# A change to a kernel

A Trainium2 kernel in raw Bass for eight cores. Each change is traced through the code before it is run; then its result is given, and at the end why.

## The inputs

From the reference program:

~~~python
kernel_name = 'mk_seq_postln_d1_jaxref_1024_dd55cb'
def setup_inputs(seed: int = 0):
    np.random.seed(seed)
    _w = jnp.asarray
    def _L0_attn_setup():
        import jax, jax.numpy as jnp
        import numpy as np
        B, S, HID = (2, 2048, 1024)
        NH, NKV, D = (16, 4, 64)
        SCALE = 1.0 / np.sqrt(D).astype(np.float32)
        SOFTCAP = 30.0
        WINDOW = 1024
        NEG = -1e+30
        key = jax.random.key(seed)
        kx, kq, kk, kv, ko = jax.random.split(key, 5)
        std = 0.02
        return {'x': jax.random.normal(kx, (B, S, HID), jnp.float32), 'Wq': jax.random.normal(kq, (NH * D, HID), jnp.float32) * std, 'Wk': jax.random.normal(kk, (NKV * D, HID), jnp.float32) * std, 'Wv': jax.random.normal(kv, (NKV * D, HID), jnp.float32) * std, 'Wo': jax.random.normal(ko, (HID, NH * D), jnp.float32) * std}
    _L0_attn_in = _L0_attn_setup()
    def _L0_ffn_setup():
        import jax, jax.numpy as jnp
        import numpy as np
        EPS = 1e-05
        def _quantize(W):
            gamma = jnp.mean(jnp.abs(W))
            return jnp.clip(jnp.round(W / (gamma + EPS)), -1.0, 1.0)
        key = jax.random.key(seed)
        k_x, k_w1, k_b1, k_w2, k_b2 = jax.random.split(key, 5)
        n_embd = 1024
        d_ff = 4 * n_embd
        B, S = (4, 4096)
        bound1 = 1.0 / np.sqrt(n_embd)
        bound2 = 1.0 / np.sqrt(d_ff)
        x = jax.random.normal(k_x, (B, S, n_embd), dtype=jnp.float32)
        W1 = jax.random.uniform(k_w1, (d_ff, n_embd), jnp.float32, -bound1, bound1)
        b1 = jax.random.uniform(k_b1, (d_ff,), jnp.float32, -bound1, bound1)
        W2 = jax.random.uniform(k_w2, (n_embd, d_ff), jnp.float32, -bound2, bound2)
        b2 = jax.random.uniform(k_b2, (n_embd,), jnp.float32, -bound2, bound2)
        return {'x': x, 'W1': W1, 'b1': b1, 'W2': W2, 'b2': b2}
    _L0_ffn_in = _L0_ffn_setup()
    _d = {
        "L0_attn_x": _L0_attn_in["x"],
        "L0_attn_Wq": _L0_attn_in["Wq"],
        "L0_attn_Wk": _L0_attn_in["Wk"],
        "L0_attn_Wv": _L0_attn_in["Wv"],
        "L0_attn_Wo": _L0_attn_in["Wo"],
        "L0_ffn_W1": _L0_ffn_in["W1"],
        "L0_ffn_b1": _L0_ffn_in["b1"],
        "L0_ffn_W2": _L0_ffn_in["W2"],
        "L0_ffn_b2": _L0_ffn_in["b2"],
    }
    _x0 = _d["L0_attn_x"]
    _d["L0_attn_x"] = jax.random.normal(jax.random.fold_in(jax.random.key(seed), 1), (4, 4096, 1024), dtype=_x0.dtype)
    del _x0
    return _d
~~~

## The kernel

This version passes the check below. Parts that the changes do not touch are left out, as marked.

~~~python
import numpy as np
import ml_dtypes
from contextlib import ExitStack
import concourse.bass as bass
import concourse.mybir as mybir
from concourse.bass_utils import run_bass_kernel_spmd
F32 = mybir.dt.float32
BF16 = mybir.dt.bfloat16
FP8 = mybir.dt.float8e4
I16 = mybir.dt.int16
AF = mybir.ActivationFunctionType
ALU = mybir.AluOpType
AX = mybir.AxisListType
NEG = -1.0e30
ROUND = 12582912.0
B, S, DM = 4, 4096, 1024
NH, NKV, HD = 16, 4, 64
WINDOW = 1024
QTOK = 2048
CTX = 3072
DCH = DM // 128
NCB = CTX // 512
NBLK = QTOK // 512
NREL = 9
CTXCH = CTX // 128
DFF = 4096
NFC = DFF // 128
EPS = 1e-5
QCNT = float(DM * DFF)
NUNIT = 32
NTILE = NUNIT * NREL
NCHUNK = NTILE // 3
NSLOT = 129
NRING = 6
NPASS = 64
def spread(slots, first, per, items):
    for n, item in enumerate(items):
        slots[first + int(n / per)].append(item)
def f1_items(k):
    return [("f1", k, fc) for fc in range(NFC)]
def f2_items(k, lo, hi):
    return [("f2", k, dc * 4 + q) for dc in range(lo, hi) for q in range(4)]
def wo_items(k):
    return [("wo", k, hc) for hc in range(DCH)]
def k_item(cb, p):
    return ("k", cb, p)
def v_items(cb):
    return [("v", cb, 0), ("v", cb, 1)]
def q_items(cb, half):
    return [("q", cb, half * 4 + j) for j in range(4)]
# ... lines 51 to 54 left out
PROLOGUE = (q_items(2, 0) + [("k", 0, 0), ("s", 0, 0), ("s", 1, 0)] + v_items(0)
            + [("s", 2, 0), ("s", 3, 0), ("k", 1, 0), ("s", 4, 0)])
SQRT_OF = {("st1", 0): 0, ("st1", 1): 1, ("st2", 0): 2, ("st1", 2): 3, ("st2", 1): 4,
           ("st1", 3): 5, ("st2", 2): 6, ("st2", 3): 7}
def plan():
    fill = [[] for _ in range(NSLOT)]
    spread(fill, 0, 2, [k_item(2, 0)] + v_items(1) + v_items(2))
    spread(fill, 3, 1.67,
           [k_item(0, 1), k_item(1, 1), k_item(2, 1)] + q_items(2, 1)
           + [k_item(3, 0)] + v_items(3) + q_items(3, 0) + [k_item(3, 1)] + q_items(3, 1)
           + [k_item(4, 0)] + v_items(4) + q_items(4, 0) + [k_item(4, 1)]
           + [k_item(5, 0)] + v_items(5) + q_items(5, 0) + [k_item(5, 1)])
    fill[15].append(("gam", 0, 0))
    spread(fill, 24, 2,
           q_items(4, 1)[:2] + wo_items(0) + q_items(4, 1)[2:]
           + [("st1", 0, 0), ("st1", 0, 1)] + q_items(5, 1))
    spread(fill, 34, 2, f1_items(0))
    fill[46].append(("gam", 1, 0))
    first = f2_items(0, 0, 1)
    for dc in range(1, 4):
        first += wo_items(1)[3 * dc - 3:3 * dc] + f2_items(0, dc, dc + 1)
    first += f2_items(0, 4, 5) + [("st1", 1, 0), ("st1", 1, 1)] + f2_items(0, 5, 8)
    spread(fill, 50, 2.2, first)
    spread(fill, 69, 3.3,
           f1_items(1)[:6] + [("st2", 0, 0), ("st2", 0, 1)] + f1_items(1)[6:]
           + f2_items(1, 0, 1) + wo_items(2) + f2_items(1, 1, 4)
           + [("st1", 2, 0), ("st1", 2, 1)] + f2_items(1, 4, 8))
    late = (f1_items(2)[:6] + [("st2", 1, 0), ("st2", 1, 1)] + f1_items(2)[6:]
            + f2_items(2, 0, 1) + wo_items(3) + f2_items(2, 1, 4)
            + [("st1", 3, 0), ("st1", 3, 1)] + f2_items(2, 4, 8)
            + f1_items(3)[:6] + [("st2", 2, 0), ("st2", 2, 1)] + f1_items(3)[6:]
            + f2_items(3, 0, 8) + [("st2", 3, 0), ("st2", 3, 1)])
    spread(fill, 92, 4, late)
    where = {item: c for c in range(NSLOT) for item in fill[c]}
    aux = [[] for _ in range(NSLOT)]
    spread(aux, 2, 2.5, [("gamma", i, 0) for i in range(32)])
    aux[15].append(("thr", 0, 0))
    spread(aux, 16, 2.2, [("quant", i, 0) for i in range(26)])
    spread(aux, 33, 2, [("quant", i, 0) for i in range(26, 32)])
    spread(aux, 19, 1.5, [("gamma", i, 0) for i in range(32, 41)])
    spread(aux, 34, 2, [("gamma", i, 0) for i in range(41, NPASS)])
    aux[46].append(("thr", 1, 0))
    spread(aux, 46, 2.3, [("quant", i, 0) for i in range(32, NPASS)])
    sqrt_at = {}
    for k in range(NBLK):
        spread(aux, where[("wo", k, DCH - 1)], 4, [("cast1", k, dc) for dc in range(DCH)])
        c = where[("st1", k, 1)] + (1 if k < 3 else 0)
        sqrt_at[c] = SQRT_OF[("st1", k)]
        spread(aux, c + 1, 4, [("norm1", k, dc) for dc in range(DCH)])
        c = where[("st2", k, 1)] + (1 if k < 3 else 0)
        sqrt_at[c] = SQRT_OF[("st2", k)]
        aux[c + (1 if k < 3 else 0)].append(("rstd2", k, 0))
    return fill, aux, sqrt_at
FILL, AUX, SQRT_AT = plan()
WHERE = {item: c for c in range(NSLOT) for item in FILL[c]}
AUX_AT = {task: c for c in range(NSLOT) for task in AUX[c]}
def group_table():
    groups, scalar_n, vector_n = {}, 0, 0
    order = [(item, "v") for item in PROLOGUE if item[0] != "s"]
    for c in range(NSLOT):
        for pos, item in enumerate(FILL[c]):
            order.append((item, "s" if item[0] == "f1" and pos in (0, 2) else "v"))
    n = 0
    for item, who in order:
        if item[0] == "f2" and item[2] % 4:
# ... lines 120 to 129 left out
GROUP = group_table()
BY_INDEX = {v[0]: v for v in GROUP.values()}
# ... lines 132 to 134 left out
        for kind, k, j in FILL[c]:
# ... lines 136 to 146 left out
            last[tiles[key]] = GROUP[(kind, k, j)][0]
    return tiles, last
TILES, TILE_LAST = tile_table()
def sync_order():
    at = {GROUP[item][0]: c for item, c in WHERE.items()}
    free = max(WHERE[("k", 5, 1)], WHERE[("q", 5, 3)]) + 1
    loads = []
    for i in range(NPASS):
        loads.append((AUX_AT[("gamma", i - 4, 0)] if i >= 4 else -1, "gamma", i, 0))
    for (kind, k, t), m in TILES.items():
        key = at[TILE_LAST[m - NRING]] if m >= NRING else free
        if k == 0 and kind != "wo":
            key = max(key, AUX_AT[("quant", (0 if kind == "f1" else 32) + 2 * t + 1, 0)])
        loads.append((key, kind, k, t))
    loads.append((8, "x", 0, 0))
    loads.append((AUX_AT[("gamma", NPASS - 1, 0)] + 1, "x", 1, 0))
    loads.append((WHERE[("wo", 2, 0)] - 2, "x", 2, 0))
    loads.append((WHERE[("wo", 3, 0)] - 2, "x", 3, 0))
    return sorted(loads, key=lambda load: load[0])
SEMS = ("consts", "lds", "vrl", "bl", "gwk", "gwv", "gwq0", "gwq1", "xb0", "xb1", "xb2", "xb3", "wos",
        "qin0", "qin1", "qin2", "qin3", "q1red", "gpart", "thr", "vch",
        "qld0", "qld1", "qld2", "qm", "q2cmp", "qout0", "qout1",
        "score", "tanh", "expd", "pv", "normd", "g", "ga", "gd",
        "w0", "w1", "w2", "w3", "w4", "w5", "xl0", "xl1",
        "cast1", "cast2", "var", "sqd", "rs1", "rs2", "x2b", "gch", "ln2o", "ln2v", "ost0", "ost1", "ost3")
def build_nc():
    nc = bass.Bass("TRN2", target_bir_lowering=False)
    xP = nc.dram_tensor("xP", [NCB, 128, DCH * 512], F32, kind="ExternalInput").ap()
    wqP = nc.dram_tensor("wqP", [2, 128, DCH * 512], F32, kind="ExternalInput").ap()
    wkP = nc.dram_tensor("wkP", [128, DCH * 256], F32, kind="ExternalInput").ap()
    wvP = nc.dram_tensor("wvP", [128, DCH * 256], F32, kind="ExternalInput").ap()
    woP = nc.dram_tensor("woP", [DCH, 128, DCH * 128], F32, kind="ExternalInput").ap()
    w1P = nc.dram_tensor("w1P", [32, 128, 1024], F32, kind="ExternalInput").ap()
    w2P = nc.dram_tensor("w2P", [32, 128, 1024], F32, kind="ExternalInput").ap()
    b1c = nc.dram_tensor("b1c", [128, NFC], F32, kind="ExternalInput").ap()
    b2c = nc.dram_tensor("b2c", [128, DCH], F32, kind="ExternalInput").ap()
    trimask = nc.dram_tensor("trimask", [128, 1024], BF16, kind="ExternalInput").ap()
    identin = nc.dram_tensor("identin", [128, 128], BF16, kind="ExternalInput").ap()
    validrep = nc.dram_tensor("validrep", [128, CTXCH * 64], BF16, kind="ExternalInput").ap()
    outP = nc.dram_tensor("outP", [NBLK, 128, DCH * 512], F32, kind="ExternalOutput").ap()
    wob = nc.dram_tensor("wob", [DCH, 128, DCH * 128], BF16).ap()
    w1q = nc.dram_tensor("w1q", [16, 128, 2048], FP8).ap()
    w2q = nc.dram_tensor("w2q", [16, 128, 2048], FP8).ap()
    es = ExitStack()
    with es:
        sem = {name: es.enter_context(nc.semaphore(name)) for name in SEMS}
        sb = lambda name, shape, dt: es.enter_context(nc.sbuf_tensor(name, shape, dt))
        ps = lambda name, shape: es.enter_context(nc.psum_tensor(name, shape, F32))
        tri_sb = sb("tri_sb", [128, 1024], BF16)
        id_sb = sb("id_sb", [128, 128], BF16)
        b1_sb = sb("b1_sb", [128, NFC], F32)
        b2_sb = sb("b2_sb", [128, DCH], F32)
# ... lines 199 to 201 left out
        gpart = sb("gpart", [128, 32], F32)
        gsum = sb("gsum", [128, 2], F32)
        inv = sb("inv", [128, 2], F32)
        cm30 = sb("cm30", [128, 1], F32)
        KT = sb("KT", [128, 2 * CTX], BF16)
        Vv = sb("Vv", [128, CTXCH * 256], BF16)
        vrep = sb("vrep", [128, CTXCH * 64], BF16)
        QT = sb("QT", [128, NBLK * DCH * 512], BF16)
# ... lines 210 to 214 left out
        mean1 = sb("mean1", [128, 512], F32)
        rstd1 = sb("rstd1", [128, 512], F32)
        mean2 = sb("mean2", [128, 512], F32)
        rstd2 = sb("rstd2", [128, 512], F32)
        var_sb = sb("var_sb", [128, 512], F32)
        sig_sb = sb("sig_sb", [128, 512], F32)
        qld = [sb(f"qld{i}", [128, 1024], F32) for i in range(3)]
        qint = [q[:].bitcast(I16).rearrange("p (n two) -> p n two", two=2)[:, :, 0] for q in qld]
        qout = [sb(f"qout{i}", [128, 1024], FP8) for i in range(2)]
        with ExitStack() as early:
            sbe = lambda name, shape, dt: early.enter_context(nc.sbuf_tensor(name, shape, dt))
            qin = [sbe(f"qin{i}", [128, 1024], F32) for i in range(4)]
# ... lines 227 to 241 left out
        x2 = [x2a, x2b_t]
# ... lines 243 to 248 left out
        def g_done(item):
            return GROUP[item][0] + 1
        def weight(tile, fc_or_dc):
            return ring8[TILES[tile] % NRING][:, fc_or_dc * 128:(fc_or_dc + 1) * 128]
        def p_sync(sync):
            def load_tile(kind, k, t):
# ... lines 255 to 263 left out
                else:
                    item = t if kind == "f1" else 16 + t
                    if k == 0:
                        sync.wait_ge(sem["qout0"], 16 * (item + 1))
                        sync.wait_ge(sem["qout1"], 16 * (item + 1))
                    dst, src = ring8[m % NRING][:, :], (w1q if kind == "f1" else w2q)[t]
                sync.dma_start(dst, src).then_inc(sem[f"w{m % NRING}"], 16)
            def x_load(k):
                if k >= 2:
                    sync.wait_ge(sem[f"ost{k % 2}"], 16 * (k // 2))
                if k == 1:
                    sync.wait_ge(sem["q1red"], NPASS)
                sync.dma_start(x2[k % 2][:, :], xP[k + 2]).then_inc(sem[f"xl{k % 2}"], 16)
            def gamma_load(i):
                if i >= 4:
                    sync.wait_ge(sem["q1red"], i - 3)
                src = w1P[i] if i < 32 else w2P[i - 32]
                sync.dma_start(qin[i % 4][:, :], src).then_inc(sem[f"qin{i % 4}"], 16)
            sync.dma_start(id_sb[:, :], identin).then_inc(sem["lds"], 16)
            sync.dma_start(tri_sb[:, :], trimask).then_inc(sem["lds"], 16)
            sync.wait_ge(sem["gwk"], 16)
            sync.dma_start(vrep[:, :], validrep).then_inc(sem["vrl"], 16)
            sync.wait_ge(sem["gwv"], 16)
            sync.dma_start(b1_sb[:, :], b1c).then_inc(sem["bl"], 16)
            sync.dma_start(b2_sb[:, :], b2c).then_inc(sem["bl"], 16)
            sync.wait_ge(sem["xb2"], 16)
            for _, kind, a, b in sync_order():
                if kind == "gamma":
                    gamma_load(a)
                elif kind == "x":
                    x_load(a)
                else:
                    load_tile(kind, a, b)
# ... lines 297 to 303 left out
        def p_gpsimd(gpsimd):
            ch = [0]
            def chain(ins):
                ins.then_inc(sem["gch"], 1)
                ch[0] += 1
                gpsimd.wait_ge(sem["gch"], ch[0])
            def xb_load(cb):
                buf, count = xbuf_of[cb]
                if cb == 4:
                    gpsimd.wait_ge(sem["g"], g_done(("k", 0, 1)))
                elif cb == 5:
                    gpsimd.wait_ge(sem["g"], g_done(("k", 1, 1)))
                gpsimd.dma_start(xb[buf][:, :], xP[cb]).then_inc(sem[f"xb{buf}"], 16)
            gpsimd.dma_start(wq_h[0][:, :], wqP[0]).then_inc(sem["gwq0"], 16)
            xb_load(2)
            gpsimd.dma_start(wk_bf[:, :], wkP).then_inc(sem["gwk"], 16)
            xb_load(0)
            gpsimd.dma_start(wv_bf[:, :], wvP).then_inc(sem["gwv"], 16)
            xb_load(1)
            gpsimd.dma_start(wq_h[1][:, :], wqP[1]).then_inc(sem["gwq1"], 16)
            for cb in (3, 4, 5):
                xb_load(cb)
            for hc in range(DCH):
                gpsimd.dma_start(wob[hc], woP[hc]).then_inc(sem["wos"], 16)
            def quant_load(i):
                src = w1P[i] if i < 32 else w2P[i - 32]
                gpsimd.dma_start(qld[i % 3][:, :], src).then_inc(sem[f"qld{i % 3}"], 16)
            def quant_store(i):
                dst = (w1q if i < 32 else w2q)[(i % 32) // 2][:, (i % 2) * 1024:(i % 2 + 1) * 1024]
                gpsimd.dma_start(dst, qout[i % 2][:, :]).then_inc(sem[f"qout{i % 2}"], 16)
            gpsimd.wait_ge(sem["q1red"], 24)
            for i in range(3):
                quant_load(i)
            for i in range(NPASS):
                w = i // 32
                if i % 32 == 0:
                    gpsimd.wait_ge(sem["thr"], w + 1)
                gpsimd.wait_ge(sem[f"qld{i % 3}"], 16 * (i // 3 + 1))
                gpsimd.tensor_scalar(qld[i % 3][:, :], qld[i % 3][:, :], inv[:, w:w + 1], ROUND,
                                     ALU.mult, ALU.add).then_inc(sem["qm"], 1)
                if i >= 1:
                    gpsimd.wait_ge(sem["q2cmp"], i)
                    quant_store(i - 1)
                    if i + 2 < NPASS:
                        quant_load(i + 2)
            gpsimd.wait_ge(sem["q2cmp"], NPASS)
            quant_store(NPASS - 1)
            def ln2_out(k):
                gpsimd.wait_ge(sem["rs2"], k + 1)
                xk = x2[k % 2]
                for dc in range(DCH if k < 3 else 4):
                    c = slice(dc * 512, (dc + 1) * 512)
                    chain(gpsimd.tensor_tensor(xk[:, c], xk[:, c], mean2[:, :], ALU.subtract))
                    gpsimd.tensor_tensor(xk[:, c], xk[:, c], rstd2[:, :], ALU.mult
                                         ).then_inc(sem["ln2o"], 1)
                    if k == 3:
                        gpsimd.wait_ge(sem["ln2o"], k * DCH + dc + 1)
                        gpsimd.dma_start(outP[k][:, c], xk[:, c]).then_inc(sem["ost1"], 16)
                if k < 3:
                    gpsimd.wait_ge(sem["ln2o"], (k + 1) * DCH)
                    gpsimd.dma_start(outP[k], xk[:, :]).then_inc(sem[f"ost{k % 2}"], 16)
            for k in range(NBLK):
                ln2_out(k)
        def p_tensor(tensor):
            def bank(item):
                n = GROUP[item][0]
                if n >= 2:
                    _, who, count = BY_INDEX[n - 2]
                    tensor.wait_ge(sem["ga" if who == "s" else "gd"], count)
                return gps[n % 2]
            def evacuated(item):
                _, who, count = GROUP[item]
                tensor.wait_ge(sem["ga" if who == "s" else "gd"], count)
# ... lines 377 to 380 left out
            def tile_in(tile):
                m = TILES[tile]
                tensor.wait_ge(sem[f"w{m % NRING}"], 16 * (m // NRING + 1))
# ... lines 384 to 394 left out
                tensor.wait_ge(sem["gwv"], 16)
# ... lines 396 to 415 left out
                tile_in(("wo", k, hc))
# ... lines 417 to 430 left out
                s = sem["cast1" if kind == "st1" else "cast2"]
# ... lines 432 to 439 left out
            def ffn1(k, fc):
                tile = ("f1", k, fc // 2)
                tile_in(tile)
                if fc == 0:
                    tensor.wait_ge(sem["x2b"], DCH * (k + 1))
                out = bank(("f1", k, fc))
                for dc in range(DCH):
                    mm = tensor.matmul(out[:, :], weight(tile, (fc % 2) * 8 + dc), QT_r[:, k, dc, :],
                                       start=(dc == 0), stop=(dc == DCH - 1))
                mm.then_inc(sem["g"], 1)
            def ffn2(k, j):
# ... lines 451 to 508 left out
            def pv(c):
# ... lines 510 to 514 left out
                P = Pst[c % 2]
# ... lines 516 to 557 left out
        def p_scalar(scalar):
            def relu(it):
                _, k, fc = it
                n = GROUP[it][0]
                scalar.wait_ge(sem["g"], n + 1)
                scalar.activation(hT[:, fc * 512:(fc + 1) * 512], gps[n % 2][:, :], AF.Relu,
                                  bias=b1_sb[:, fc:fc + 1], scale=1.0).then_inc(sem["ga"], 1)
            def sigma(n):
                scalar.wait_ge(sem["var"], n + 1)
                if n >= 1:
                    scalar.wait_ge(sem["rs1"], sum(1 for key, m in SQRT_OF.items() if m < n and key[0] == "st1"))
                    scalar.wait_ge(sem["rs2"], sum(1 for key, m in SQRT_OF.items() if m < n and key[0] == "st2"))
                scalar.activation(sig_sb[:, :], var_sb[:, :], AF.Sqrt).then_inc(sem["sqd"], 1)
            def tanh(T):
                scalar.wait_ge(sem["score"], T + 1)
                if T % 3 == 0 and T >= 3:
                    scalar.wait_ge(sem["expd"], T // 3)
                scalar.activation(Tst[:, (T % 3) * 1024:(T % 3 + 1) * 1024], spsP[T % 2][:, :],
                                  AF.Tanh, scale=1.0 / 240.0).then_inc(sem["tanh"], 1)
            scalar.wait_ge(sem["consts"], 1)
            scalar.wait_ge(sem["bl"], 16 * 2)
            for c in range(NSLOT):
                if c < NCHUNK:
                    for T in range(3 * c, 3 * c + 3):
                        tanh(T)
                if c >= 1 and len(FILL[c - 1]) > 2 and FILL[c - 1][2][0] == "f1":
                    relu(FILL[c - 1][2])
                if c < NCHUNK:
                    scalar.wait_ge(sem["tanh"], 3 * c + 3)
                    if c >= 2:
                        scalar.wait_ge(sem["pv"], c - 1)
                    scalar.activation(Pst[c % 2][:, :], Tst[:, :], AF.Exp, bias=cm30[:, :],
                                      scale=30.0).then_inc(sem["expd"], 1)
                if FILL[c] and FILL[c][0][0] == "f1":
                    relu(FILL[c][0])
                if c in SQRT_AT:
                    sigma(SQRT_AT[c])
        def p_vector(vector):
            ch = [0]
            def chain(ins):
                ins.then_inc(sem["vch"], 1)
                ch[0] += 1
                vector.wait_ge(sem["vch"], ch[0])
# ... lines 601 to 612 left out
            def gamma_reduce(i):
                vector.wait_ge(sem[f"qin{i % 4}"], 16 * (i // 4 + 1))
                vector.tensor_reduce(
                    qred[:, (i % 32) * 8:(i % 32) * 8 + 8], qin[i % 4][:].rearrange("p (a x) -> p a x", a=8),
                    AX.X, ALU.add, apply_absolute_value=True).then_inc(sem["q1red"], 1)
            def gamma_parts(w):
                vector.wait_ge(sem["q1red"], 32 * (w + 1))
                vector.tensor_reduce(
                    gpart[:, w * 16:(w + 1) * 16],
                    qred[:, :].rearrange("p (a x) -> p a x", a=16),
                    AX.X, ALU.add).then_inc(sem["gpart"], 1)
            def thresholds(w):
                chain(vector.tensor_scalar(gsum[:, w:w + 1], gsum[:, w:w + 1], 1.0 / QCNT, EPS,
                                           ALU.mult, ALU.add))
                vector.reciprocal(inv[:, w:w + 1], gsum[:, w:w + 1]).then_inc(sem["thr"], 1)
            def quantize(i):
                vector.wait_ge(sem["qm"], i + 1)
                if i >= 2:
                    vector.wait_ge(sem[f"qout{i % 2}"], 16 * (i // 2))
                vector.tensor_scalar(qout[i % 2][:, :], qint[i % 3], 1.0, -1.0, ALU.min, ALU.max,
                                     saturate=False).then_inc(sem["q2cmp"], 1)
            def cast1(k, dc):
                xk = x2[k % 2]
                c = slice(dc * 512, (dc + 1) * 512)
                if dc == 0:
                    vector.wait_ge(sem["gd"], GROUP[("wo", k, DCH - 1)][2])
                chain(vector.tensor_copy(QT_r[:, k, dc, :], xk[:, c]))
                vector.tensor_tensor(sq1[:, c], QT_r[:, k, dc, :], QT_r[:, k, dc, :], ALU.mult
                                     ).then_inc(sem["cast1"], 1)
            def cast2(k, dc):
                xk = x2[k % 2]
                c = slice(dc * 512, (dc + 1) * 512)
                vector.wait_ge(sem["gd"], GROUP[("f2", k, dc * 4)][2])
                chain(vector.tensor_copy(QT_r[:, k, dc, :], xk[:, c]))
                vector.tensor_tensor(sq2[:, c], QT_r[:, k, dc, :], QT_r[:, k, dc, :], ALU.mult
                                     ).then_inc(sem["cast2"], 1)
            def norm1(k, dc):
                xk = x2[k % 2]
                c = slice(dc * 512, (dc + 1) * 512)
                if dc == 0:
                    vector.wait_ge(sem["sqd"], SQRT_OF[("st1", k)] + 1)
                    vector.reciprocal(rstd1[:, :], sig_sb[:, :]).then_inc(sem["rs1"], 1)
                chain(vector.tensor_tensor(xk[:, c], xk[:, c], mean1[:, :], ALU.subtract))
                if dc == 0:
                    vector.wait_ge(sem["rs1"], k + 1)
                chain(vector.tensor_tensor(xk[:, c], xk[:, c], rstd1[:, :], ALU.mult))
                vector.tensor_copy(QT_r[:, k, dc, :], xk[:, c]).then_inc(sem["x2b"], 1)
            def rstd_2(k):
                vector.wait_ge(sem["sqd"], SQRT_OF[("st2", k)] + 1)
                vector.reciprocal(rstd2[:, :], sig_sb[:, :]).then_inc(sem["rs2"], 1)
                if k < 3:
                    return
                vector.wait_ge(sem["rs2"], k + 1)
# ... lines 666 to 671 left out
            def evacuate(it):
                kind, k, j = it
                n = GROUP[it][0]
                src = gps[n % 2]
                if kind == "f2" and j % 4 != 3:
                    return
                vector.wait_ge(sem["g"], n + 1)
                if kind == "k":
                    vector.tensor_copy(KT[:, j * CTX + k * 512: j * CTX + k * 512 + 512], src[:, :]
                                       ).then_inc(sem["gd"], 1)
                elif kind == "v":
                    vector.tensor_copy(Vv[:, (k * 4 + 2 * j) * 256: (k * 4 + 2 * j) * 256 + 512],
                                       src[:, :]).then_inc(sem["gd"], 1)
                elif kind == "q":
                    vector.tensor_copy(QT_r[:, k - 2, j, :], src[:, :]).then_inc(sem["gd"], 1)
                elif kind == "wo":
                    if j == 0:
                        vector.wait_ge(sem[f"xl{k % 2}"], 16 * (k // 2 + 1))
                    xs = x2[k % 2][:, j * 512:(j + 1) * 512]
                    vector.tensor_tensor(xs, src[:, :], xs, ALU.add).then_inc(sem["gd"], 1)
                elif kind == "gam":
                    vector.tensor_reduce(
                        gsum[:, k:k + 1], src[:, 0:16], AX.X, ALU.add).then_inc(sem["gd"], 1)
                    vector.wait_ge(sem["gd"], GROUP[it][2])
                elif kind == "f1":
                    vector.tensor_scalar(hT[:, j * 512:(j + 1) * 512], src[:, :],
                                         b1_sb[:, j:j + 1], 0.0, ALU.add, ALU.max
                                         ).then_inc(sem["gd"], 1)
                elif kind == "f2":
                    dc = j // 4
                    xs = x2[k % 2][:, dc * 512:(dc + 1) * 512]
                    vector.scalar_tensor_tensor(xs, src[:, :], b2_sb[:, dc:dc + 1], xs,
                                                ALU.add, ALU.add).then_inc(sem["gd"], 1)
                    cast2(k, dc)
                else:
                    mean = mean1 if kind == "st1" else mean2
                    if j == 0:
                        if kind == "st2" and k >= 1:
                            vector.wait_ge(sem["ln2o"], DCH * k)
                        vector.tensor_single_scalar(mean[:, :], src[:, :], 1.0 / DM, ALU.mult
                                                    ).then_inc(sem["gd"], 1)
                        vector.wait_ge(sem["gd"], GROUP[it][2])
                    else:
                        m = SQRT_OF[(kind, k)]
                        if m >= 1:
                            vector.wait_ge(sem["sqd"], m)
                        chain(vector.tensor_tensor(var_sb[:, :], mean[:, :], mean[:, :], ALU.mult))
                        vector.scalar_tensor_tensor(var_sb[:, :], src[:, :], 1.0 / DM, var_sb[:, :],
                                                    ALU.mult, ALU.subtract).then_inc(sem["gd"], 1)
                        vector.wait_ge(sem["gd"], GROUP[it][2])
                        vector.tensor_scalar(var_sb[:, :], var_sb[:, :], 0.0, EPS, ALU.max, ALU.add
                                             ).then_inc(sem["var"], 1)
            def side_work(task):
                kind, k, j = task
                if kind == "gamma":
                    gamma_reduce(k)
                elif kind == "thr":
                    thresholds(k)
                elif kind == "quant":
                    quantize(k)
                elif kind == "cast1":
                    cast1(k, j)
                elif kind == "norm1":
                    norm1(k, j)
                else:
                    rstd_2(k)
# ... lines 738 to 740 left out
            for it in PROLOGUE:
                if it[0] != "s":
                    evacuate(it)
            vector.wait_ge(sem["bl"], 16 * 2)
            for c in range(NSLOT):
                for w in range(2):
                    if ("gam", w, 0) in FILL[c]:
                        gamma_parts(w)
                tasks = list(AUX[c])
                evac = [it for it in FILL[c][:2] if GROUP[it][1] == "v"]
                if c % 3 and tasks and evac and tasks[0][0] in ("gamma", "quant"):
                    side_work(tasks.pop(0))
                for n, it in enumerate(evac):
                    evacuate(it)
                    if n == 0 and len(evac) == 2 and tasks and tasks[0][0] in ("gamma", "quant"):
                        side_work(tasks.pop(0))
                if c % 3 == 2 and c < NCHUNK:
                    normalize(c // 3)
                for it in FILL[c][2:]:
                    if GROUP[it][1] == "v":
                        evacuate(it)
                for task in tasks:
                    side_work(task)
        with nc.Block() as blk:
            blk.sync(p_sync)
# ... lines 766 to 770 left out
_NC = None
def _get_nc():
    global _NC
    if _NC is None:
        _NC = build_nc()
    return _NC
def _rows(a, lead):
    return a.reshape(lead, 128, -1).transpose(1, 0, 2)
def _host_inputs(inputs):
# ... lines 780 to 783 left out
    wo = np.asarray(inputs["L0_attn_Wo"], dtype=np.float32)
# ... lines 785 to 798 left out
    w1P = np.ascontiguousarray(
        w1.T.reshape(DCH, 128, NFC, 128).transpose(2, 1, 0, 3).reshape(32, 128, 1024))
    w2P = np.ascontiguousarray(
        w2.T.reshape(4, 8, 128, DCH, 128).transpose(3, 0, 2, 1, 4).reshape(32, 128, 1024))
    b1c = np.ascontiguousarray(b1.reshape(NFC, 128).T)
    b2c = np.ascontiguousarray(b2.reshape(DCH, 128).T)
# ... lines 805 to 808 left out
    trim = np.ascontiguousarray(
        np.concatenate([np.tile(m0, (1, 4)), np.tile(m8, (1, 4))],
# ... lines 811 to 818 left out
        xc = np.zeros((CTX, DM), dtype=np.float32)
# ... lines 820 to 845 left out
~~~

## The check

Each version is built for the chip and then run in the instruction-level simulator with its race detector on. The run must end, and the outputs must be finite and agree with the reference within bounds. A version can fail by a data race, a semaphore race, a deadlock, NaN or inf, wrong values, a read of memory that it has not written, or a refusal by the build. The simulator fills memory that was never written with NaN and refuses most reads of bytes that still belong to an earlier tile.

## Change 1, to the kernel above

~~~diff
--- before.py
+++ after.py
@@ -7,7 +7,6 @@
 F32 = mybir.dt.float32
 BF16 = mybir.dt.bfloat16
 FP8 = mybir.dt.float8e4
-I16 = mybir.dt.int16
 AF = mybir.ActivationFunctionType
 ALU = mybir.AluOpType
 AX = mybir.AxisListType
@@ -33,6 +32,7 @@
 NSLOT = 129
 NRING = 6
 NPASS = 64
+NQO = 2
 def spread(slots, first, per, items):
     for n, item in enumerate(items):
         slots[first + int(n / per)].append(item)
@@ -56,20 +56,21 @@
             + [("s", 2, 0), ("s", 3, 0), ("k", 1, 0), ("s", 4, 0)])
 SQRT_OF = {("st1", 0): 0, ("st1", 1): 1, ("st2", 0): 2, ("st1", 2): 3, ("st2", 1): 4,
            ("st1", 3): 5, ("st2", 2): 6, ("st2", 3): 7}
+COST = {"gamma": 1.25, "cast1": 0.95, "rstd1": 3.4, "norm1": 1.25}
+ROOM = (3.8, 3.8, 1.3)
 def plan():
     fill = [[] for _ in range(NSLOT)]
     spread(fill, 0, 2, [k_item(2, 0)] + v_items(1) + v_items(2))
-    spread(fill, 3, 1.67,
+    spread(fill, 3, 1.63,
            [k_item(0, 1), k_item(1, 1), k_item(2, 1)] + q_items(2, 1)
-           + [k_item(3, 0)] + v_items(3) + q_items(3, 0) + [k_item(3, 1)] + q_items(3, 1)
+           + [k_item(3, 0)] + v_items(3) + q_items(3, 0) + [k_item(3, 1)]
            + [k_item(4, 0)] + v_items(4) + q_items(4, 0) + [k_item(4, 1)]
-           + [k_item(5, 0)] + v_items(5) + q_items(5, 0) + [k_item(5, 1)])
-    fill[15].append(("gam", 0, 0))
-    spread(fill, 24, 2,
-           q_items(4, 1)[:2] + wo_items(0) + q_items(4, 1)[2:]
-           + [("st1", 0, 0), ("st1", 0, 1)] + q_items(5, 1))
+           + [k_item(5, 0)] + v_items(5) + q_items(5, 0) + [k_item(5, 1)] + q_items(3, 1))
+    fill[16].append(("gam", 0, 0))
+    spread(fill, 25, 2, wo_items(0) + q_items(4, 1)[:2] + [("st1", 0, 0), ("st1", 0, 1)]
+           + q_items(4, 1)[2:] + q_items(5, 1))
     spread(fill, 34, 2, f1_items(0))
-    fill[46].append(("gam", 1, 0))
+    fill[43].append(("gam", 1, 0))
     first = f2_items(0, 0, 1)
     for dc in range(1, 4):
         first += wo_items(1)[3 * dc - 3:3 * dc] + f2_items(0, dc, dc + 1)
@@ -87,23 +88,33 @@
     spread(fill, 92, 4, late)
     where = {item: c for c in range(NSLOT) for item in fill[c]}
     aux = [[] for _ in range(NSLOT)]
-    spread(aux, 2, 2.5, [("gamma", i, 0) for i in range(32)])
-    aux[15].append(("thr", 0, 0))
-    spread(aux, 16, 2.2, [("quant", i, 0) for i in range(26)])
-    spread(aux, 33, 2, [("quant", i, 0) for i in range(26, 32)])
-    spread(aux, 19, 1.5, [("gamma", i, 0) for i in range(32, 41)])
-    spread(aux, 34, 2, [("gamma", i, 0) for i in range(41, NPASS)])
-    aux[46].append(("thr", 1, 0))
-    spread(aux, 46, 2.3, [("quant", i, 0) for i in range(32, NPASS)])
+    used = [0.0] * NSLOT
+    def pack(first, tasks, share=1.0, over=0.0):
+        c = first
+        for task in tasks:
+            while used[c] + COST[task[0]] > share * ROOM[c % 3] + over and c < NSLOT - 1:
+                c += 1
+            aux[c].append(task)
+            used[c] += COST[task[0]]
     sqrt_at = {}
     for k in range(NBLK):
-        spread(aux, where[("wo", k, DCH - 1)], 4, [("cast1", k, dc) for dc in range(DCH)])
-        c = where[("st1", k, 1)] + (1 if k < 3 else 0)
+        c = where[("wo", k, DCH - 1)]
+        pack(c, [("cast1", k, dc) for dc in range(DCH)], 1.0, 5.0)
+        c = where[("st1", k, 1)] + 1
         sqrt_at[c] = SQRT_OF[("st1", k)]
-        spread(aux, c + 1, 4, [("norm1", k, dc) for dc in range(DCH)])
+        pack(c, [("rstd1", k, 0)], 1.0, 3.5)
+        pack(c + 1, [("norm1", k, dc) for dc in range(DCH)], 1.0, 4.0)
         c = where[("st2", k, 1)] + (1 if k < 3 else 0)
         sqrt_at[c] = SQRT_OF[("st2", k)]
         aux[c + (1 if k < 3 else 0)].append(("rstd2", k, 0))
+    pack(2, [("gamma", i, 0) for i in range(32)])
+    aux[16].append(("thr", 0, 0))
+    for n, i in enumerate(range(32, 46)):
+        pack(18 + n, [("gamma", i, 0)])
+    pack(33, [("gamma", i, 0) for i in range(46, NPASS)])
+    assert max(c for c in range(NSLOT) if ("gamma", 31, 0) in aux[c]) < 16
+    assert max(c for c in range(NSLOT) if ("gamma", 63, 0) in aux[c]) < 43
+    aux[43].append(("thr", 1, 0))
     return fill, aux, sqrt_at
 FILL, AUX, SQRT_AT = plan()
 WHERE = {item: c for c in range(NSLOT) for item in FILL[c]}
@@ -113,7 +124,8 @@
     order = [(item, "v") for item in PROLOGUE if item[0] != "s"]
     for c in range(NSLOT):
         for pos, item in enumerate(FILL[c]):
-            order.append((item, "s" if item[0] == "f1" and pos in (0, 2) else "v"))
+            few = len(FILL[c]) < 3
+            order.append((item, "s" if item[0] == "f1" and pos in (0, 2) and not few else "v"))
     n = 0
     for item, who in order:
         if item[0] == "f2" and item[2] % 4:
@@ -147,16 +159,18 @@
             last[tiles[key]] = GROUP[(kind, k, j)][0]
     return tiles, last
 TILES, TILE_LAST = tile_table()
+QUANT_AT = ([15 + n * 2 // 3 for n in range(32)] + [43 + n * 2 // 3 for n in range(32)])
 def sync_order():
     at = {GROUP[item][0]: c for item, c in WHERE.items()}
     free = max(WHERE[("k", 5, 1)], WHERE[("q", 5, 3)]) + 1
     loads = []
     for i in range(NPASS):
         loads.append((AUX_AT[("gamma", i - 4, 0)] if i >= 4 else -1, "gamma", i, 0))
+        loads.append((QUANT_AT[max(i - 3, 0)], "quant", i, 0))
     for (kind, k, t), m in TILES.items():
         key = at[TILE_LAST[m - NRING]] if m >= NRING else free
         if k == 0 and kind != "wo":
-            key = max(key, AUX_AT[("quant", (0 if kind == "f1" else 32) + 2 * t + 1, 0)])
+            key = max(key, QUANT_AT[(0 if kind == "f1" else 32) + 2 * t + 1] + 1)
         loads.append((key, kind, k, t))
     loads.append((8, "x", 0, 0))
     loads.append((AUX_AT[("gamma", NPASS - 1, 0)] + 1, "x", 1, 0))
@@ -165,7 +179,7 @@
     return sorted(loads, key=lambda load: load[0])
 SEMS = ("consts", "lds", "vrl", "bl", "gwk", "gwv", "gwq0", "gwq1", "xb0", "xb1", "xb2", "xb3", "wos",
         "qin0", "qin1", "qin2", "qin3", "q1red", "gpart", "thr", "vch",
-        "qld0", "qld1", "qld2", "qm", "q2cmp", "qout0", "qout1",
+        "qld0", "qld1", "qld2", "q2cmp", "qout0", "qout1", "xc",
         "score", "tanh", "expd", "pv", "normd", "g", "ga", "gd",
         "w0", "w1", "w2", "w3", "w4", "w5", "xl0", "xl1",
         "cast1", "cast2", "var", "sqd", "rs1", "rs2", "x2b", "gch", "ln2o", "ln2v", "ost0", "ost1", "ost3")
@@ -202,6 +216,8 @@
         gpart = sb("gpart", [128, 32], F32)
         gsum = sb("gsum", [128, 2], F32)
         inv = sb("inv", [128, 2], F32)
+        lim = sb("lim", [128, 2], F32)
+        nlim = sb("nlim", [128, 2], F32)
         cm30 = sb("cm30", [128, 1], F32)
         KT = sb("KT", [128, 2 * CTX], BF16)
         Vv = sb("Vv", [128, CTXCH * 256], BF16)
@@ -217,10 +233,9 @@
         mean2 = sb("mean2", [128, 512], F32)
         rstd2 = sb("rstd2", [128, 512], F32)
         var_sb = sb("var_sb", [128, 512], F32)
-        sig_sb = sb("sig_sb", [128, 512], F32)
+        sig_sb = var_sb
         qld = [sb(f"qld{i}", [128, 1024], F32) for i in range(3)]
-        qint = [q[:].bitcast(I16).rearrange("p (n two) -> p n two", two=2)[:, :, 0] for q in qld]
-        qout = [sb(f"qout{i}", [128, 1024], FP8) for i in range(2)]
+        qout = [sb(f"qout{i}", [128, 1024], BF16) for i in range(NQO)]
         with ExitStack() as early:
             sbe = lambda name, shape, dt: early.enter_context(nc.sbuf_tensor(name, shape, dt))
             qin = [sbe(f"qin{i}", [128, 1024], F32) for i in range(4)]
@@ -264,8 +279,8 @@
                 else:
                     item = t if kind == "f1" else 16 + t
                     if k == 0:
-                        sync.wait_ge(sem["qout0"], 16 * (item + 1))
-                        sync.wait_ge(sem["qout1"], 16 * (item + 1))
+                        for n in (2 * item, 2 * item + 1):
+                            sync.wait_ge(sem[f"qout{n % NQO}"], 16 * (n // NQO + 1))
                     dst, src = ring8[m % NRING][:, :], (w1q if kind == "f1" else w2q)[t]
                 sync.dma_start(dst, src).then_inc(sem[f"w{m % NRING}"], 16)
             def x_load(k):
@@ -279,17 +294,25 @@
                     sync.wait_ge(sem["q1red"], i - 3)
                 src = w1P[i] if i < 32 else w2P[i - 32]
                 sync.dma_start(qin[i % 4][:, :], src).then_inc(sem[f"qin{i % 4}"], 16)
+            def quant_load(i):
+                if i == 0:
+                    sync.wait_ge(sem["q1red"], 28)
+                if i >= 3:
+                    sync.wait_ge(sem["q2cmp"], i - 2)
+                src = w1P[i] if i < 32 else w2P[i - 32]
+                sync.dma_start(qld[i % 3][:, :], src).then_inc(sem[f"qld{i % 3}"], 16)
             sync.dma_start(id_sb[:, :], identin).then_inc(sem["lds"], 16)
             sync.dma_start(tri_sb[:, :], trimask).then_inc(sem["lds"], 16)
+            sync.dma_start(b1_sb[:, :], b1c).then_inc(sem["bl"], 16)
+            sync.dma_start(b2_sb[:, :], b2c).then_inc(sem["bl"], 16)
             sync.wait_ge(sem["gwk"], 16)
             sync.dma_start(vrep[:, :], validrep).then_inc(sem["vrl"], 16)
-            sync.wait_ge(sem["gwv"], 16)
-            sync.dma_start(b1_sb[:, :], b1c).then_inc(sem["bl"], 16)
-            sync.dma_start(b2_sb[:, :], b2c).then_inc(sem["bl"], 16)
             sync.wait_ge(sem["xb2"], 16)
             for _, kind, a, b in sync_order():
                 if kind == "gamma":
                     gamma_load(a)
+                elif kind == "quant":
+                    quant_load(a)
                 elif kind == "x":
                     x_load(a)
                 else:
@@ -311,8 +334,10 @@
                 buf, count = xbuf_of[cb]
                 if cb == 4:
                     gpsimd.wait_ge(sem["g"], g_done(("k", 0, 1)))
+                    gpsimd.wait_ge(sem["q1red"], 6)
                 elif cb == 5:
                     gpsimd.wait_ge(sem["g"], g_done(("k", 1, 1)))
+                    gpsimd.wait_ge(sem["q1red"], 14)
                 gpsimd.dma_start(xb[buf][:, :], xP[cb]).then_inc(sem[f"xb{buf}"], 16)
             gpsimd.dma_start(wq_h[0][:, :], wqP[0]).then_inc(sem["gwq0"], 16)
             xb_load(2)
@@ -324,30 +349,30 @@
             for cb in (3, 4, 5):
                 xb_load(cb)
             for hc in range(DCH):
+                gpsimd.wait_ge(sem["q1red"], 20 + hc)
                 gpsimd.dma_start(wob[hc], woP[hc]).then_inc(sem["wos"], 16)
-            def quant_load(i):
-                src = w1P[i] if i < 32 else w2P[i - 32]
-                gpsimd.dma_start(qld[i % 3][:, :], src).then_inc(sem[f"qld{i % 3}"], 16)
-            def quant_store(i):
-                dst = (w1q if i < 32 else w2q)[(i % 32) // 2][:, (i % 2) * 1024:(i % 2 + 1) * 1024]
-                gpsimd.dma_start(dst, qout[i % 2][:, :]).then_inc(sem[f"qout{i % 2}"], 16)
-            gpsimd.wait_ge(sem["q1red"], 24)
-            for i in range(3):
-                quant_load(i)
-            for i in range(NPASS):
+            def quantize(i):
                 w = i // 32
                 if i % 32 == 0:
                     gpsimd.wait_ge(sem["thr"], w + 1)
                 gpsimd.wait_ge(sem[f"qld{i % 3}"], 16 * (i // 3 + 1))
-                gpsimd.tensor_scalar(qld[i % 3][:, :], qld[i % 3][:, :], inv[:, w:w + 1], ROUND,
-                                     ALU.mult, ALU.add).then_inc(sem["qm"], 1)
-                if i >= 1:
-                    gpsimd.wait_ge(sem["q2cmp"], i)
-                    quant_store(i - 1)
-                    if i + 2 < NPASS:
-                        quant_load(i + 2)
-            gpsimd.wait_ge(sem["q2cmp"], NPASS)
-            quant_store(NPASS - 1)
+                q = qld[i % 3][:, :]
+                chain(gpsimd.tensor_scalar(q, q, lim[:, w:w + 1], nlim[:, w:w + 1], ALU.min, ALU.max))
+                chain(gpsimd.tensor_scalar(q, q, inv[:, w:w + 1], ROUND, ALU.mult, ALU.add))
+                if i >= NQO:
+                    gpsimd.wait_ge(sem[f"qout{i % NQO}"], 16 * (i // NQO))
+                gpsimd.tensor_scalar(qout[i % NQO][:, :], q, -ROUND, 1.0, ALU.add, ALU.mult
+                                     ).then_inc(sem["q2cmp"], 1)
+                gpsimd.wait_ge(sem["q2cmp"], i + 1)
+                dst = (w1q if i < 32 else w2q)[(i % 32) // 2][:, (i % 2) * 1024:(i % 2 + 1) * 1024]
+                gpsimd.dma_start(dst, qout[i % NQO][:, :]).then_inc(sem[f"qout{i % NQO}"], 16)
+            def ln1_center(k):
+                gpsimd.wait_ge(sem["gd"], GROUP[("st1", k, 0)][2])
+                xk = x2[k % 2]
+                for dc in range(DCH):
+                    c = slice(dc * 512, (dc + 1) * 512)
+                    gpsimd.tensor_tensor(xk[:, c], xk[:, c], mean1[:, :], ALU.subtract
+                                         ).then_inc(sem["xc"], 1)
             def ln2_out(k):
                 gpsimd.wait_ge(sem["rs2"], k + 1)
                 xk = x2[k % 2]
@@ -362,8 +387,17 @@
                 if k < 3:
                     gpsimd.wait_ge(sem["ln2o"], (k + 1) * DCH)
                     gpsimd.dma_start(outP[k], xk[:, :]).then_inc(sem[f"ost{k % 2}"], 16)
-            for k in range(NBLK):
-                ln2_out(k)
+            for i in range(NPASS):
+                quantize(i)
+                if i == 23:
+                    ln1_center(0)
+            ln1_center(1)
+            ln2_out(0)
+            ln1_center(2)
+            ln2_out(1)
+            ln1_center(3)
+            ln2_out(2)
+            ln2_out(3)
         def p_tensor(tensor):
             def bank(item):
                 n = GROUP[item][0]
@@ -440,10 +474,10 @@
             def ffn1(k, fc):
                 tile = ("f1", k, fc // 2)
                 tile_in(tile)
-                if fc == 0:
-                    tensor.wait_ge(sem["x2b"], DCH * (k + 1))
                 out = bank(("f1", k, fc))
                 for dc in range(DCH):
+                    if fc == 0:
+                        tensor.wait_ge(sem["x2b"], DCH * k + dc + 1)
                     mm = tensor.matmul(out[:, :], weight(tile, (fc % 2) * 8 + dc), QT_r[:, k, dc, :],
                                        start=(dc == 0), stop=(dc == DCH - 1))
                 mm.then_inc(sem["g"], 1)
@@ -559,14 +593,12 @@
             def relu(it):
                 _, k, fc = it
                 n = GROUP[it][0]
+                scalar.wait_ge(sem["bl"], 16 * 2)
                 scalar.wait_ge(sem["g"], n + 1)
                 scalar.activation(hT[:, fc * 512:(fc + 1) * 512], gps[n % 2][:, :], AF.Relu,
                                   bias=b1_sb[:, fc:fc + 1], scale=1.0).then_inc(sem["ga"], 1)
             def sigma(n):
                 scalar.wait_ge(sem["var"], n + 1)
-                if n >= 1:
-                    scalar.wait_ge(sem["rs1"], sum(1 for key, m in SQRT_OF.items() if m < n and key[0] == "st1"))
-                    scalar.wait_ge(sem["rs2"], sum(1 for key, m in SQRT_OF.items() if m < n and key[0] == "st2"))
                 scalar.activation(sig_sb[:, :], var_sb[:, :], AF.Sqrt).then_inc(sem["sqd"], 1)
             def tanh(T):
                 scalar.wait_ge(sem["score"], T + 1)
@@ -575,7 +607,6 @@
                 scalar.activation(Tst[:, (T % 3) * 1024:(T % 3 + 1) * 1024], spsP[T % 2][:, :],
                                   AF.Tanh, scale=1.0 / 240.0).then_inc(sem["tanh"], 1)
             scalar.wait_ge(sem["consts"], 1)
-            scalar.wait_ge(sem["bl"], 16 * 2)
             for c in range(NSLOT):
                 if c < NCHUNK:
                     for T in range(3 * c, 3 * c + 3):
@@ -622,15 +653,10 @@
                     qred[:, :].rearrange("p (a x) -> p a x", a=16),
                     AX.X, ALU.add).then_inc(sem["gpart"], 1)
             def thresholds(w):
-                chain(vector.tensor_scalar(gsum[:, w:w + 1], gsum[:, w:w + 1], 1.0 / QCNT, EPS,
+                chain(vector.tensor_scalar(lim[:, w:w + 1], gsum[:, w:w + 1], 1.0 / QCNT, EPS,
                                            ALU.mult, ALU.add))
-                vector.reciprocal(inv[:, w:w + 1], gsum[:, w:w + 1]).then_inc(sem["thr"], 1)
-            def quantize(i):
-                vector.wait_ge(sem["qm"], i + 1)
-                if i >= 2:
-                    vector.wait_ge(sem[f"qout{i % 2}"], 16 * (i // 2))
-                vector.tensor_scalar(qout[i % 2][:, :], qint[i % 3], 1.0, -1.0, ALU.min, ALU.max,
-                                     saturate=False).then_inc(sem["q2cmp"], 1)
+                vector.tensor_single_scalar(nlim[:, w:w + 1], lim[:, w:w + 1], -1.0, ALU.mult)
+                vector.reciprocal(inv[:, w:w + 1], lim[:, w:w + 1]).then_inc(sem["thr"], 1)
             def cast1(k, dc):
                 xk = x2[k % 2]
                 c = slice(dc * 512, (dc + 1) * 512)
@@ -646,15 +672,15 @@
                 chain(vector.tensor_copy(QT_r[:, k, dc, :], xk[:, c]))
                 vector.tensor_tensor(sq2[:, c], QT_r[:, k, dc, :], QT_r[:, k, dc, :], ALU.mult
                                      ).then_inc(sem["cast2"], 1)
+            def rstd_1(k):
+                vector.wait_ge(sem["sqd"], SQRT_OF[("st1", k)] + 1)
+                vector.reciprocal(rstd1[:, :], sig_sb[:, :]).then_inc(sem["rs1"], 1)
             def norm1(k, dc):
                 xk = x2[k % 2]
                 c = slice(dc * 512, (dc + 1) * 512)
                 if dc == 0:
-                    vector.wait_ge(sem["sqd"], SQRT_OF[("st1", k)] + 1)
-                    vector.reciprocal(rstd1[:, :], sig_sb[:, :]).then_inc(sem["rs1"], 1)
-                chain(vector.tensor_tensor(xk[:, c], xk[:, c], mean1[:, :], ALU.subtract))
-                if dc == 0:
                     vector.wait_ge(sem["rs1"], k + 1)
+                vector.wait_ge(sem["xc"], DCH * k + dc + 1)
                 chain(vector.tensor_tensor(xk[:, c], xk[:, c], rstd1[:, :], ALU.mult))
                 vector.tensor_copy(QT_r[:, k, dc, :], xk[:, c]).then_inc(sem["x2b"], 1)
             def rstd_2(k):
@@ -694,6 +720,7 @@
                         gsum[:, k:k + 1], src[:, 0:16], AX.X, ALU.add).then_inc(sem["gd"], 1)
                     vector.wait_ge(sem["gd"], GROUP[it][2])
                 elif kind == "f1":
+                    vector.wait_ge(sem["bl"], 16 * 2)
                     vector.tensor_scalar(hT[:, j * 512:(j + 1) * 512], src[:, :],
                                          b1_sb[:, j:j + 1], 0.0, ALU.add, ALU.max
                                          ).then_inc(sem["gd"], 1)
@@ -714,7 +741,10 @@
                     else:
                         m = SQRT_OF[(kind, k)]
                         if m >= 1:
-                            vector.wait_ge(sem["sqd"], m)
+                            vector.wait_ge(sem["rs1"], sum(1 for key, o in SQRT_OF.items()
+                                                           if o < m and key[0] == "st1"))
+                            vector.wait_ge(sem["rs2"], sum(1 for key, o in SQRT_OF.items()
+                                                           if o < m and key[0] == "st2"))
                         chain(vector.tensor_tensor(var_sb[:, :], mean[:, :], mean[:, :], ALU.mult))
                         vector.scalar_tensor_tensor(var_sb[:, :], src[:, :], 1.0 / DM, var_sb[:, :],
                                                     ALU.mult, ALU.subtract).then_inc(sem["gd"], 1)
@@ -727,8 +757,8 @@
                     gamma_reduce(k)
                 elif kind == "thr":
                     thresholds(k)
-                elif kind == "quant":
-                    quantize(k)
+                elif kind == "rstd1":
+                    rstd_1(k)
                 elif kind == "cast1":
                     cast1(k, j)
                 elif kind == "norm1":
@@ -741,25 +771,22 @@
             for it in PROLOGUE:
                 if it[0] != "s":
                     evacuate(it)
-            vector.wait_ge(sem["bl"], 16 * 2)
             for c in range(NSLOT):
                 for w in range(2):
                     if ("gam", w, 0) in FILL[c]:
                         gamma_parts(w)
-                tasks = list(AUX[c])
-                evac = [it for it in FILL[c][:2] if GROUP[it][1] == "v"]
-                if c % 3 and tasks and evac and tasks[0][0] in ("gamma", "quant"):
-                    side_work(tasks.pop(0))
-                for n, it in enumerate(evac):
-                    evacuate(it)
-                    if n == 0 and len(evac) == 2 and tasks and tasks[0][0] in ("gamma", "quant"):
-                        side_work(tasks.pop(0))
+                for it in FILL[c][:2]:
+                    if GROUP[it][1] == "v":
+                        evacuate(it)
+                first = 1 if c % 3 == 2 and AUX[c] and AUX[c][0][0] == "gamma" else 0
+                for task in AUX[c][:first]:
+                    side_work(task)
                 if c % 3 == 2 and c < NCHUNK:
                     normalize(c // 3)
                 for it in FILL[c][2:]:
                     if GROUP[it][1] == "v":
                         evacuate(it)
-                for task in tasks:
+                for task in AUX[c][first:]:
                     side_work(task)
         with nc.Block() as blk:
             blk.sync(p_sync)
~~~

### Trace

1. The hunks, in order.
   - I16 goes. NQO = 2 is new.
   - plan: COST/ROOM and `pack` replace `spread` for aux. q(3,1), wo(0), gam and thr move. The quant aux tasks go and a rstd1 task appears.
   - group_table: `few = len(FILL[c]) < 3` changes the owner, "s" or "v", of f1 groups.
   - sync_order: QUANT_AT and quant loads are added.
   - SEMS: qm is dropped, xc added.
   - SBUF: lim and nlim are added, sig_sb becomes var_sb, qout becomes BF16.
   - p_sync: qout waits rewritten, quant_load added, the bl loads moved.
   - p_gpsimd: q1red waits, quantize, ln1_center.
   - p_tensor: x2b is waited for per dc.
   - p_scalar: bl waits go into relu, rs waits leave sigma. The slot loop itself loses no line.
   - p_vector: thresholds, rstd_1, norm1, the var waits and the task order.

2. Gamma packing. Room 3.8/3.8/1.3 at cost 1.25 gives 3, 3 and 1 tasks for c%3 = 0, 1, 2. From slot 2: gamma 0; slot 3: 1-3; slot 4: 4-6; slot 13: 25-27; slot 14: 28; slot 15: 29-31. The first assert (< 16) holds. Slot 28 holds eight cast1 tasks (7.6), slot 31 rstd1, slots 32 and 33 four norm1 each (5.0). So gamma 42 lands in 29, 43 and 44 in 30, and 45 in 34. The rest run 34: 46, 47; 35: 48; 36: 49-51; 37: 52-54; 38: 55; 39: 56-58; 40: 59-61; 41: 62; 42: 63. The second assert (< 43) holds.

3. Can the sync queue block itself? Quant 3 and 4 have key 15 and wait for q2cmp 1 and 2, so for thr 1, so for gamma 31. Gamma 31's load has the key of gamma 27, slot 13, and is ahead in the queue. Quant 27 has key QUANT_AT[24] = 31 and waits for q2cmp 25, which comes after ln1_center(0). That needs st1(0,0) in slot 30; gamma 44, the last one in slot 30, has its load at slot 26's key, ahead. Quant 35 has key 43 and needs thr 2; every gamma load has a key at or below slot 39. No cycle.

4. qld reuse: load i waits for q2cmp i-2, set by the third op of quantize(i-3), the last access to qld[i%3]. The two in-place ops before it are chained. qout is rewritten after `sem[f"qout{i % NQO}"], 16 * (i // NQO)`, so the old store has landed. The store casts BF16 to FP8 from the GpSimd queue, which the Trainium skill's DMA page gives as the engine for casts. qout gains 2 KiB in all and sig_sb returns 2 KiB.

5. nlim has no increment of its own: `vector.tensor_single_scalar(nlim...)` precedes `vector.reciprocal(inv...).then_inc(sem["thr"], 1)`. lim is chained before both. GpSimd reads nlim after thr. The order of nlim rests on the Vector queue being strict FIFO, which the PSUM page states; it is a mild risk at most.

6. var_sb in place: Sqrt overwrites var_sb, the reciprocal reads it, and the next var waits for rs1/rs2. Could Vector wait for its own later reciprocal? st2(0,1) is in slot 71 and needs rs1 ≥ 2; rstd1(1) is in slot 64. st1(2,1) is in slot 86 and needs rs2 ≥ 1; rstd2(0) is in slot 73. st1(3,1) is in 106, rstd2(1) in 95. st2(2,1) is in 112, rstd1(3) in 107. Each reciprocal is earlier.

7. q(3,1) now follows k(5,1): its indices 31-34 give slots 22-23. `free` is computed from k(5,1) in slot 21 and q(5,3) in slot 20, so 22. Whether ring tiles overlie xb[3] lies in left-out allocation and load_tile lines; no finding rests on it.

8. norm1 multiplies after `vector.wait_ge(sem["xc"], DCH * k + dc + 1)`. ln1_center waits for gd of st1(k,0), so mean1 is written, and cast1 precedes st1 because the stats matmuls read its output (lines partly left out). The x2b wait in ffn1 rises by one per dc and ends at the old value. Closed.

9. The `few` hunk. f1(0) is spread from slot 34 at two per slot: slot 34 is [("f1",0,0), ("f1",0,1)]. The preceding spread has 18 items from slot 25 and ends in 33, and the next spread begins at 50, so len(FILL[34]) = 2 and few is true. Both items become "v". Before the change, pos 0 was "s". Slot 43 has gam appended as a third item, so its pos 0 stays "s".

10. Who evacuates ("f1",0,0) now? Vector: `for it in FILL[c][:2]: if GROUP[it][1] == "v": evacuate(it)`, which writes hT[:, 0:512] from gps[n % 2] and increments gd. Does Scalar skip it? Its loop still reads `if FILL[c] and FILL[c][0][0] == "f1": relu(FILL[c][0])`. That tests only the kind; it never looks at GROUP[it][1]. relu, printed whole, has no owner test either: it waits for bl and `sem["g"], n + 1`, then writes hT[:, 0:512] from gps[n % 2] and increments ga.

11. So in slot 34 both engines wait for the same g value, then read the same PSUM bank and write the same 512 columns of hT. Does any wait order them? Vector's f1 branch waits for bl and g only; Scalar's relu does the same. Neither waits for the other's ga or gd. The two writes are unordered on every schedule. The PSUM page also says that ScalarE and VectorE reading one bank × quadrant at once collide.

12. The next use of that bank: bank() waits by `_, who, count = BY_INDEX[n - 2]`, here "v", so on gd alone. That wait alone does not cover Scalar's read. The double evacuation is repeated in the two-item f1 slots 34 to 49 other than 43.

13. Does the semaphore count fail first? ga is incremented about nine times before slot 43, whose "s" group is the first to be waited for by its owner count. Those waits pass early, but that comes after slot 34. All ga increments come from Scalar in order, so the first conflict is in memory.

14. Weighing: steps 2 to 6 and 8 close, step 7 stays open on unseen lines, and step 5 is mild. Steps 9 to 12 give a certain conflict at ("f1",0,0): double evacuation by Scalar and Vector with no ordering. The values written would be nearly equal, and the detector is expected to speak before any comparison, whatever the values. The forecast is a data race on hT and the gps bank.

Verdict before the run: it fails with a data race (chance of passing: 4 in 100).

### Result

The version failed with a data race.

~~~text
PsumBankConflict: PSUM bank conflict (core 0): DVE READ(gps1) and the earlier Activation READ(gps1) both use PSUM bank 7, partitions 0-31, and nothing orders them: the earlier instruction is Activation instruction #142 and engine DVE is only synchronized with Activation instructions through #140.
Prior Instruction I-9208 : ACT Activation out=[dt.bfloat16@hT_set:[[16384, 128], [1, 512]]] in=[dt.float32@gps1_set:[[512, 128], [1, 512]], dt.float32@b1_sb_set:[[32, 128], [1, 1]], 1, 0] func=ActivationFunctionType.Relu  update:S[ga]++1
Current Instruction I-7952 : DVE TensorScalarPtr out=[dt.bfloat16@hT_set:[[16384, 128], [1, 512]]] in=[dt.float32@gps1_set:[[512, 128], [1, 512]], dt.float32@b1_sb_set:[[32, 128], [1, 1]], 0] op0=AluOpType.add reverse0=False op1=AluOpType.max reverse1=False apply_transpose=False is_tensor_scalar_addr=False is_scalar_tensor_tensor=False is_tensor_tensor_scan=False negate_second_output=False  update:S[gd]++1
~~~

## Trying a fix

Steps 9 to 11 found it: Activation #142 is slot 34's relu of ("f1", 0, 0), group 67, hence gps1; DVE's evacuation reads bank 7 knowing Activation only through #140. Scalar must obey GROUP's owner; gating there keeps the change's reassignment. The position-2 test gets the same guard.

~~~diff
--- before.py
+++ after.py
@@ -612,5 +612,6 @@
                     for T in range(3 * c, 3 * c + 3):
                         tanh(T)
-                if c >= 1 and len(FILL[c - 1]) > 2 and FILL[c - 1][2][0] == "f1":
+                if (c >= 1 and len(FILL[c - 1]) > 2 and FILL[c - 1][2][0] == "f1"
+                        and GROUP[FILL[c - 1][2]][1] == "s"):
                     relu(FILL[c - 1][2])
                 if c < NCHUNK:
@@ -620,5 +621,5 @@
                     scalar.activation(Pst[c % 2][:, :], Tst[:, :], AF.Exp, bias=cm30[:, :],
                                       scale=30.0).then_inc(sem["expd"], 1)
-                if FILL[c] and FILL[c][0][0] == "f1":
+                if FILL[c] and FILL[c][0][0] == "f1" and GROUP[FILL[c][0]][1] == "s":
                     relu(FILL[c][0])
                 if c in SQRT_AT:
~~~

Each f1 group now has one evacuator, and ga rises only for groups owned by "s", so the counts in bank() match again. Vector alone handles the two-item slots, after norm1 has finished for that block. The later pool order, quantize(63) before ln1_center(1), closes because its load has key 61 and norm1(1) starts in slot 65. Open risks are the in-place var_sb, nlim's missing increment and the rewritten quantization. Chance of passing: 83 in 100.

The patched version passed the check.

The pass confirms that one evacuator per f1 group ends the conflict; no chip run was made. The patch cures it, with no added wait, and keeps the move of two-item slots to Vector. Only the position-0 guard acts: `pos in (0, 2) and not few` makes position-2 f1 items "s" anyway. "group 67" is likely, since `group_table` is partly left out.

## Why change 1 failed

The deciding rule, from the message and the PSUM page: two engines on one bank and quadrant must be ordered, two reads included. The kernel before the change gave an f1 item at position 0 always to "s", matching Scalar's test by kind, so Vector skipped the item.

A run on a chip could be harmed: the Trainium skill says overlapping ScalarE and VectorE reads of a bank raise `PSUM_COLLISION` and return mostly wrong data.

The trace in hindsight. The forecast was right. Steps 9 to 11 decided it.

Step 3 is false in "every gamma load has a key at or below slot 39": gamma 63's load takes the slot of gamma 59, which is 40. The no-cycle conclusion stands, since 40 is below 43.

The results settle the race. The patched version keeps step 5's nlim without its own increment and whatever overlay step 7 could not see; its pass clears both in the simulator only. Steps 7 and 8 rested partly on left-out lines.

To carry over. When a change alters which engine owns a work item in a table, check that every engine's loop still selects exactly the items that the owner field gives it. A test by the item's kind or position is sound only while it agrees with that field.
